# A change to a kernel

A Trainium2 kernel in raw Bass. Each change is traced through the code before it is run; then its result is given, and at the end why.

## The inputs

From the reference program:

~~~python
kernel_name = 'mk_adj_resnorm_d2_adj_r2_a782b7'
_drawn_inputs = setup_inputs
def setup_inputs(seed: int=0):
    np.random.seed(seed)
    _w = jnp.asarray
    def _rec_inputs():
        import jax
        import jax.numpy as jnp
        _gk = jax.random.key(seed)
        x = -0.0002928 + 1 * jax.random.normal(jax.random.fold_in(_gk, 1), (2048, 512), jnp.float32)
        _a = jax.random.bernoulli(jax.random.fold_in(_gk, 2), 0.00390625, (2048, 2048))
        _af = _a.astype(jnp.float32)
        adj = _af
        return (x, adj)
    x, adj = _rec_inputs()
    def _L0_gnn_setup():
        import jax, jax.numpy as jnp
        import numpy as np
        N = 2048
        D_IN = 512
        H = 16
        DH = D_IN // H
        ALPHA = 0.2
        MASK_VAL = -65500.0
        key = jax.random.key(seed)
        ks = jax.random.split(key, 7)
        x = jax.random.normal(ks[0], (N, D_IN), dtype=jnp.float32)
        adj = jax.random.randint(ks[1], (N, N), 0, 2).astype(jnp.float32)
        s = 1.0 / np.sqrt(D_IN)
        W_seq = jax.random.normal(ks[2], (D_IN, D_IN), dtype=jnp.float32) * s
        a1 = jax.random.normal(ks[3], (DH,), dtype=jnp.float32) / np.sqrt(DH)
        a2 = jax.random.normal(ks[4], (DH,), dtype=jnp.float32) / np.sqrt(DH)
        W_out = jax.random.normal(ks[5], (D_IN, D_IN), dtype=jnp.float32) * s
        b_out = jax.random.normal(ks[6], (D_IN,), dtype=jnp.float32) * 0.01
        return {'x': x, 'adj': adj, 'W_seq': W_seq, 'a1': a1, 'a2': a2, 'W_out': W_out, 'b_out': b_out}
    _L0_gnn_all = _L0_gnn_setup()
    _L0_gnn_in = {k: v for k, v in _L0_gnn_all.items() if k in ('W_seq', 'a1', 'a2', 'W_out', 'b_out')}
    del _L0_gnn_all
    def _L1_gnn_setup():
        import jax, jax.numpy as jnp
        import numpy as np
        N = 4096
        D = 512
        def adjacent_mat(adj):
            adj = adj + jnp.eye(adj.shape[0], dtype=adj.dtype)
            deg = jnp.sum(adj, axis=1)
            dinv = jnp.where(deg > 0, deg ** (-0.5), 0.0).astype(adj.dtype)
            return dinv[:, None] * adj * dinv[None, :]
        key = jax.random.key(seed)
        k1, k2 = jax.random.split(key)
        x = jax.random.normal(k1, (N, D), dtype=jnp.float32)
        Coefficient2 = 1e-08 * jnp.ones((N, N), dtype=jnp.float32)
        A = jax.random.uniform(k2, (N, N), dtype=jnp.float32)
        return {'x': x, 'Coefficient2': Coefficient2, 'A': A}
    _L1_gnn_all = _L1_gnn_setup()
    _L1_gnn_in = {k: v for k, v in _L1_gnn_all.items() if k in ()}
    del _L1_gnn_all
    return {'x': x, 'adj': adj, 'L0_gnn_W_seq': _L0_gnn_in['W_seq'], 'L0_gnn_a1': _L0_gnn_in['a1'], 'L0_gnn_a2': _L0_gnn_in['a2'], 'L0_gnn_W_out': _L0_gnn_in['W_out'], 'L0_gnn_b_out': _L0_gnn_in['b_out']}
def setup_inputs(seed=0):
    import zlib
    import numpy as np
    out = dict(_drawn_inputs(seed))
    spreads = {}
    factors = {}
    for name, (base, spread) in spreads.items():
        noise = np.random.default_rng([zlib.crc32(name.encode()), seed]).standard_normal(out[name].shape)
        drawn = base * np.exp(spread * noise) if base else spread * noise
        out[name] = jnp.asarray(drawn.astype(out[name].dtype))
    for name, factor in factors.items():
        out[name] = (out[name] * factor).astype(out[name].dtype)
    return out
~~~

## The kernel

This version passes the check below. Parts that the changes do not touch are left out, as marked.

~~~python
import concourse.bass as bass
from concourse import mybir
from contextlib import ExitStack
N, D, H = 2048, 512, 16
P = 128
NB = N // P
KB = D // P
DH = D // H
C = DH + 1
CH = 512
IPB = 4
NG = NB // IPB
VC = 2 * C
GC = 2 * VC
IW = GC
WIDE = IPB - 1
NACT = 11
NDVE = NB - NACT
NACT0 = 9
NDVE0 = NB - NACT0
LOW = 2.0 ** 11
VLOW = 2.0 ** 7
VSCALE = 64.0
EPS = 1e-5
ALPHA = 0.2
fp32 = mybir.dt.float32
fp16 = mybir.dt.float16
# ... lines 28 to 32 left out
ALU = mybir.AluOpType
ACT = mybir.ActivationFunctionType
AX = mybir.AxisListType
MASK8 = 8.0
ADJ8 = 136.0
ADJ1 = -2.0 ** -6
S_SCALE = -2.0 ** -5
STEEP = 2.0 ** 40
QCUTS = [0, 4, 8, 12, 15, NB]
Q = len(QCUTS) - 1
EARLY = KB - 1
FIRST = 6
SEQ_BANK = [0, 1, 3, 4, 5, 6] + [b % 2 for b in range(FIRST, NB)]
SUM_BANK, S_BANK, AB_BANK = 2, 3, 7
RQ = 4
XCUTS = [0, 1, 2, 4, 8, 12, NB]
QUADS = [(0, 0), (1, 1), (0, 1), (1, 0), (2, 2), (0, 2), (2, 0), (1, 2), (2, 1)]
UNITS = [(4 * R + i, c) for R, c in QUADS for i in range(4)]
NU = len(UNITS)
KEPT = 3 * NB // 4
S_AT = 5
def build(nc, x, x_turned, adj_turned, w_seq, a1, a2, w_out, b_out, out):
    ctx = ExitStack()
    with ctx:
        def sb(name, shape, dt):
            return ctx.enter_context(nc.sbuf_tensor(name, shape, dt))
        def sem(name):
            return ctx.enter_context(nc.semaphore(name))
        K = 1024
        NST = 4
        adjT = sb("adjT", [P, NB, N], u8)
        S8 = sb("S8", [P, NB, N], u8)
        big = sb("big", [P, 64 * K], u8)
        seq = sb("seq", [P, NB, H, C], fp32)
# ... lines 67 to 70 left out
        Wt = sb("Wt", [P, NB, 2, C], fp32)
# ... lines 72 to 74 left out
        vv = sb("vv", [P, 2, NB, H], fp32)
# ... lines 76 to 82 left out
        ones16 = sb("ones16", [H, P], fp32)
# ... lines 84 to 94 left out
        VN = NB * GC
        vals = room[:, 0:2 * VN].rearrange("p (s b c) -> p s b c", s=2, b=NB)
# ... lines 97 to 103 left out
        xT = seq[:, :, :, :].rearrange("p b h c -> p b (h c)")[:, :, 0:D].rearrange("p b (k i) -> p b k i", k=KB)
        W = rows[:, 1, :].rearrange("p (k n) -> p k n", k=KB)
# ... lines 106 to 108 left out
        z16 = big[:, 0:32 * K].bitcast(fp16).rearrange("p (b s n) -> p b s n", b=NB, s=2)
        r16 = big[:, 32 * K:64 * K].bitcast(fp16).rearrange("p (b s n) -> p b s n", b=NB, s=2)
        WO = big[:, 32 * K:40 * K].bitcast(fp32).rearrange("p (k n) -> p k n", k=KB)
# ... lines 112 to 122 left out
        psum = ctx.enter_context(nc.psum_tensor("pb", [P, 8, CH], fp32))
        pb = [psum[:, k, :] for k in range(8)]
        def sums(k, part):
            return bass.AP(psum, (NG * k) * CH + part * C, [[8 * CH, P], [CH, NG], [IW, IPB], [1, C]])
        def wide_low(k):
            return bass.AP(psum, (NG * k) * CH + VC, [[8 * CH, P], [CH, NG], [IW, WIDE], [1, VC]])
        def last_low(k):
            return psum[:, NG * k:NG * (k + 1), WIDE * IW + VC:WIDE * IW + VC + C]
        def by_bank(t):
            return t.rearrange("p (g i) c -> p g i c", g=NG)
        a_dram = nc.dram_tensor("a_rows", (H, N), fp32, kind="Internal").ap()
        w_in = [sem(f"w_in{k}") for k in range(KB)]
        a12_in = sem("a12_in")
        bias_in = sem("bias_in")
        x_in = [sem(f"x_in{k}") for k in range(len(XCUTS) - 1)]
        adj_in = [sem(f"adj_in{k}") for k in range(NST)]
        consts = sem("consts")
        ones_in = sem("ones_in")
        wmul = sem("wmul")
        wmul1 = sem("wmul1")
        wab_ok = sem("wab_ok")
        seq_mm = sem("seq_mm")
        seq_ok = sem("seq_ok")
        ab_mm = sem("ab_mm")
        ab_ok = sem("ab_ok")
# ... lines 148 to 169 left out
        act_masked = sem("act_masked")
        dve_cmp = sem("dve_cmp")
# ... lines 172 to 174 left out
        weighted_ok = sem("weighted_ok")
        high_ok = sem("high_ok")
        vals_ok = sem("vals_ok")
# ... lines 178 to 194 left out
        hT_ok = sem("hT_ok")
# ... lines 196 to 214 left out
        p2_sum = sem("p2_sum")
        p2_part = sem("p2_part")
        o_ok = sem("o_ok")
        out_done = [sem(f"out_done{k}") for k in range(2)]
        block = ctx.enter_context(nc.Block())
        near_v = adj_turned.rearrange("(b p) n -> b p n", p=P)
        x_v = x.rearrange("(b p) n -> b p n", p=P)
        out_v = out.rearrange("(b p) n -> b p n", p=P)
        def times_a(engine, s, done):
            engine.tensor_tensor(wtmp[:, s, :, :].rearrange("p k (h d) -> p (k h) d", d=DH),
                                 W.rearrange("p k (h d) -> p (k h) d", d=DH),
                                 a12[:, s, :].unsqueeze(1).broadcast_to((P, KB * H, DH)),
                                 ALU.mult).then_inc(done, 1)
        def bank_of(n):
            return (2 * n + 4) % 8
        @block.sync
        def _(sp):
            def load_x(q):
                b0, b1 = XCUTS[q], XCUTS[q + 1]
                sp.dma_start(xT[:, b0:b1, :, :].rearrange("p b k i -> p b (k i)"), x_turned[:, b0:b1, :])\
                  .then_inc(x_in[q], 16)
            load_x(0)
            for k in range(KB):
                sp.dma_start(W[:, k, :], w_seq[k * P:(k + 1) * P, :]).then_inc(w_in[k], 16)
            sp.dma_start(a12[:, 0, :], a1.rearrange("(o d) -> o d", o=1).broadcast_to((P, DH))).then_inc(a12_in, 16)
            sp.dma_start(a12[:, 1, :], a2.rearrange("(o d) -> o d", o=1).broadcast_to((P, DH))).then_inc(a12_in, 16)
            for q in range(1, len(XCUTS) - 1):
                load_x(q)
            for b in range(NB):
                if b >= NST:
                    sp.wait_ge(near_ok, b - NST + 1)
                sp.dma_start(stage[:, b % NST, :], near_v[b]).then_inc(adj_in[b % NST], 16)
            sp.dma_start(S8[:, 0:KEPT, 3 * CH:], adjT[:, 0:KEPT, 3 * CH:]).then_inc(kept_ok, 16)
            sp.wait_ge(near_ok, NB)
            sp.dma_start(S8[:, KEPT:, :], adjT[:, KEPT:, :]).then_inc(kept_ok, 16)
            sp.wait_ge(seq_mm, NB)
            for q in range(RQ):
                at = slice(q * (N // RQ), (q + 1) * (N // RQ))
                sp.dma_start(rows[:, 1, at], a_dram[1:2, at].broadcast_to((P, N // RQ))).then_inc(rows_in[1], 16)
            for h in range(H - 2):
                if h == 0:
                    sp.wait_ge(first_masked, NG)
                else:
                    sp.wait_ge(masked, NB * h)
                for q in range(RQ):
                    at = slice(q * (N // RQ), (q + 1) * (N // RQ))
                    if q:
                        sp.wait_ge(rows_in[h % 2], 16 * (RQ * (h // 2 + 1) + q))
                    sp.dma_start(rows[:, h % 2, at], a_dram[h + 2:h + 3, at].broadcast_to((P, N // RQ)))\
                      .then_inc(rows_in[h % 2], 16)
            sp.wait_ge(group_done, NG * H)
            sp.dma_start(WO, w_out.rearrange("(k p) n -> p k n", p=P)).then_inc(wo_in, 16)
            sp.dma_start(bias, b_out.rearrange("(o d) -> o d", o=1).broadcast_to((P, D))).then_inc(bias_in, 16)
            sp.wait_ge(group_done, NG * (H + 1))
            for b in range(NB):
                if b >= 2:
                    sp.wait_ge(elu_ok, b - 1)
                sp.dma_start(xres[:, b % 2, :], x_v[b]).then_inc(xres_in[b % 2], 16)
            for b in range(NB):
                sp.wait_ge(o_ok, b + 1)
                sp.dma_start(out_v[b], o_sb[:, b % 2, :]).then_inc(out_done[b % 2], 16)
            for k in range(2):
                sp.wait_ge(out_done[k], 16 * NB // 2)
        @block.gpsimd
        def _(pool):
# ... lines 280 to 324 left out
            for n in range(2 * NB):
# ... lines 326 to 328 left out
                pool.wait_ge(mv_ok, n + 1)
                pool.tensor_scalar(rstd[:, s:s + 1], mv[:, s, 1:2], 1.0, EPS, ALU.mult, ALU.add).then_inc(var_ok, 1)
                pool.wait_ge(var_ok, n + 1)
                pool.tensor_tensor(rstd[:, s:s + 1], rstd[:, s:s + 1], chalf[:, 0:1], ALU.pow).then_inc(rstd_ok, 1)
        @block.scalar
        def _(act):
            def near(b):
                act.wait_ge(adj_in[b % NST], 16 * (b // NST + 1))
                act.activation(adjT[:, b, :].bitcast(fp8), stage[:, b % NST, :], ACT.Copy, scale=ADJ1,
                               accum_out=rsum[:, b:b + 1], saturate=False).then_inc(near_ok, 1)
            def seq_out(b):
                act.wait_ge(seq_mm, b + 1)
                act.activation(seq[:, b, :, 0:DH], pb[SEQ_BANK[b]][:, :].rearrange("p (h d) -> p h d", h=H),
                               ACT.Copy).then_inc(seq_ok, 1)
            def compare(slot, t, h):
                act.activation(masks[:, slot, t, :].bitcast(i8), rows[:, 1 - slot, :], ACT.Relu,
                               bias=steepb[:, t, bass.ds(h, 1)], scale=STEEP).then_inc(act_masked, 1)
            def late(k, heads):
                act.wait_ge(group_done, (heads + 1) * NG)
                act.wait_ge(low_read, heads)
                act.activation(by_bank(Rl[:, :, :])[:, :, 0:WIDE, :], wide_low(k), ACT.Copy, scale=1.0 / VLOW).then_inc(low_ok, 1)
                act.activation(by_bank(Rl[:, :, :])[:, :, WIDE, C:VC], last_low(k), ACT.Copy, scale=1.0 / VLOW).then_inc(low_ok, 1)
            def last_late(k, g):
                act.wait_ge(group_done, H * NG + g + 1)
                act.activation(by_bank(Rl[:, :, :])[:, g, 0:WIDE, :], wide_low(k)[:, g, :, :], ACT.Copy, scale=1.0 / VLOW).then_inc(low_ok, 1)
                act.activation(Rl[:, IPB * g + WIDE, C:VC], last_low(k)[:, g, :], ACT.Copy, scale=1.0 / VLOW).then_inc(low_ok, 1)
            for b in range(3):
                near(b)
            act.wait_ge(abrow_mm, 4)
            act.activation(abrow, pb[AB_BANK][:, :], ACT.Copy).then_inc(abrow_ok, 1)
            act.wait_ge(abrow_ok, 1)
            for c in range(4):
                act.dma_start(a_dram[:, c * CH:(c + 1) * CH], abrow[2 * H * c:2 * H * c + H, :]).then_inc(arow_out, 16)
            for b in range(FIRST):
                seq_out(b)
            act.wait_ge(arow_out, 64)
            for q in range(RQ):
                at = slice(q * (N // RQ), (q + 1) * (N // RQ))
                act.dma_start(rows[:, 0, at], a_dram[0:1, at].broadcast_to((P, N // RQ))).then_inc(rows_in[0], 16)
            near(3)
            near(4)
            seq_out(6)
            near(5)
            seq_out(7)
            near(6)
            act.wait_ge(e_in, 1)
            act.activation(vv[:, 0, :, :], bcol[:, :, :], ACT.Exp).then_inc(e_ok, 1)
            act.activation(vv[:, 1, :, :], bcol[:, :, :], ACT.Exp, scale=ALPHA).then_inc(e_ok, 1)
            act.activation(up[:, :, :], Wt[:, :, 0, 0:H], ACT.Exp, scale=ALPHA - 1.0).then_inc(e_ok, 1)
            near(7)
            seq_out(8)
            near(8)
            act.wait_ge(rows_in[0], 16 * RQ)
            compare(1, 0, 0)
            seq_out(9)
            near(9)
            near(10)
            seq_out(10)
            compare(1, 1, 0)
            near(11)
            seq_out(11)
            near(12)
            compare(1, 2, 0)
            near(13)
            seq_out(12)
            near(14)
            seq_out(13)
            near(15)
            seq_out(14)
            compare(1, 3, 0)
            compare(1, 4, 0)
            seq_out(15)
            act.wait_ge(sums_mm, 4)
            act.activation(sums16, pb[SUM_BANK][:, :], ACT.Copy).then_inc(sums_ok, 1)
            for t in range(5, NACT0):
                compare(1, t, 0)
            act.wait_ge(near_ok, NB)
            def head(h, k, next_rows):
                act.wait_ge(rows_in[(k + 1) % 2], next_rows)
                for t in range(NACT):
                    compare(k, t, h + 1)
            act.wait_ge(group_done, NG)
            head(0, 0, 16 * RQ)
            with act.Fori(0, H // 2 - 1) as hp:
                for k, h0 in ((1, 1), (0, 2)):
                    late(1 - k, hp * 2 + h0)
                    head(hp * 2 + h0, k, hp * (16 * RQ) + 16 * RQ * (1 + (h0 + 1) // 2))
            late(0, H - 1)
            act.wait_ge(low_read, H)
            for g in range(NG):
                last_late(1, g)
            def turn(b, count, k0, k1):
                act.wait_ge(h_turned, count)
                if b >= 2:
                    act.wait_ge(o_mm, b - 1)
                act.activation(hT[:, b % 2, k0:k1, :],
                               pb[b % 2][:, k0 * P:k1 * P].rearrange("p (k n) -> p k n", k=k1 - k0),
                               ACT.Copy).then_inc(hT_ok, 1)
            def expo(b):
                act.wait_ge(t_ok, b + 1)
# ... lines 429 to 431 left out
            def z_high(b):
                act.wait_ge(x1_ok, b + 1)
                act.activation(z16[:, b, 0, :], x1[:, b, :], ACT.Copy, scale=dinv[:, b:b + 1]).then_inc(z_hi_ok, 1)
            def lowpart(n, dst):
                act.wait_ge(lo32_ok, n + 1)
                act.activation(dst, t3[:, n % 2, :], ACT.Copy, scale=LOW).then_inc(part_ok, 1)
# ... lines 438 to 462 left out
        def _(dve):
# ... lines 464 to 480 left out
            def maximum():
                ab_v = pb[AB_BANK][:, :].rearrange("p (m c s h) -> p c m s h", m=4, c=4, s=2)
                dve.wait_ge(ab_mm, 1)
                dve.tensor_copy(up[:, :, :].rearrange("p (c m) h -> p c m h", c=4), ab_v[:, :, :, 0, :]).then_inc(ab_ok, 1)
                dve.tensor_copy(bcol[:, :, :].rearrange("p (c m) h -> p c m h", c=4), ab_v[:, :, :, 1, :]).then_inc(ab_ok, 1)
                dve.wait_ge(ab_ok, 2)
                dve.tensor_reduce(bmaxp[:, :], bcol[:, :, :].rearrange("p b h -> p h b"), axis=AX.X,
                                  op=ALU.max).then_inc(bmax_p, 1)
                dve.tensor_scalar(negb[:, :, :], bcol[:, :, :], -1.0, None, ALU.mult).then_inc(prep, 1)
                dve.tensor_scalar(steepb[:, :, :], bcol[:, :, :], STEEP, None, ALU.mult).then_inc(prep, 1)
            def top_of():
                dve.wait_ge(top_turned, 1)
                dve.tensor_reduce(top[:, 0:1], pb[AB_BANK][0:H, 0:P], axis=AX.X, op=ALU.max).then_inc(top_ok, 1)
                dve.wait_ge(top_ok, 1)
                dve.tensor_scalar(top[:, 1:1 + H], ident[0:H, 0:H], top[:, 0:1], None, ALU.mult).then_inc(top_ok, 1)
            def less_max():
                dve.wait_ge(top_mm, 1)
                dve.tensor_copy(bmax[:, :], pb[AB_BANK][:, P:P + H]).then_inc(bmax_ok, 1)
                dve.wait_ge(bmax_ok, 1)
                bm = bmax[:, :].unsqueeze(1).broadcast_to((P, NB, H))
                dve.wait_ge(prep, 2)
                dve.tensor_tensor(bcol[:, :, :], bcol[:, :, :], bm, ALU.subtract).then_inc(prep, 1)
                dve.tensor_tensor(Wt[:, :, 0, 0:H], up[:, :, :], bm, ALU.add).then_inc(prep, 1)
                dve.wait_ge(prep, 4)
                dve.tensor_scalar(Wt[:, :, 0, 0:H], Wt[:, :, 0, 0:H], 0.0, None, ALU.max).then_inc(e_in, 1)
# ... lines 506 to 514 left out
            def cut(slot, t):
                m = masks[:, slot, t, :].bitcast(u32)
                dve.tensor_tensor(m, m, adjT[:, t, :].bitcast(u32), ALU.bitwise_and).then_inc(masked, 1)
            def s_outs(n0, n1):
                for n in range(n0, n1):
                    s_out(n)
            def whole_rows(t0, t1):
                for t in range(t0, t1):
                    own_compare(1, NACT0 + t, 0)
            def empties(c):
                dve.wait_ge(fill_mm, c + 1)
                dve.tensor_scalar(fill[:, c, :], pb[S_BANK + c][:, :], 0.0, ADJ8, ALU.is_equal, ALU.mult)\
                   .then_inc(fill_ok, 1)
            def filled(c):
                at = slice(c * CH, (c + 1) * CH)
                a = adjT[:, :, at].bitcast(u32)
                dve.wait_ge(fill_ok, c + 1)
                dve.tensor_tensor(a, a, fill[:, c, :].bitcast(u32).unsqueeze(1).broadcast_to((P, NB, CH // 4)),
                                  ALU.bitwise_or).then_inc(near_full, 1)
            def first_cut(c):
                at = slice(c * CH, (c + 1) * CH)
                m = masks[:, 1, :, at].bitcast(u32)
                dve.wait_ge(near_full, c + 1)
                dve.tensor_tensor(m, m, adjT[:, :, at].bitcast(u32), ALU.bitwise_and).then_inc(first_masked, 1)
            maximum()
            top_of()
            less_max()
            s_outs(0, 4)
            dve.wait_ge(e_ok, 3)
            for kind, sign in ((0, 1.0), (1, -1.0)):
                dve.tensor_scalar(vv[:, kind, :, :], vv[:, kind, :, :], sign * VSCALE * VLOW, None,
                                  ALU.mult).then_inc(scal_ok, 1)
            dve.wait_ge(rows_in[0], 16 * RQ)
            whole_rows(0, 3)
            s_outs(4, 16)
            whole_rows(3, 5)
            s_outs(16, NU)
            whole_rows(5, NDVE0)
            dve.wait_ge(s_ok, NU)
            dve.wait_ge(kept_ok, 32)
            for c in range(NG):
                empties(c)
                filled(c)
                if c == 2:
                    dve.wait_ge(act_masked, NACT0)
                    dve.wait_ge(dve_cmp, NDVE0)
                    first_cut(0)
            for c in range(1, NG):
                first_cut(c)
            dve.wait_ge(deg_mm, 1)
            row_sums = pb[AB_BANK][:, 0:NB].rearrange("p (m c) -> p c m", m=4)
            dve.tensor_tensor(deg[:, :].rearrange("p (c m) -> p c m", c=4), row_sums,
                              rsum[:, :].rearrange("p (c m) -> p c m", c=4), ALU.add).then_inc(deg_sum, 1)
            dve.tensor_scalar(full[:, :].rearrange("p (c m) -> p c m", c=4), row_sums, 0.0, 1.0 / ADJ1,
                              ALU.is_lt, ALU.mult).then_inc(prep, 1)
            dve.wait_ge(deg_sum, 1)
            dve.tensor_scalar(deg[:, :], deg[:, :], 0.5 / ADJ1, 1.0, ALU.mult, ALU.add).then_inc(deg_r, 1)
            def s_pair(r, k):
                n = NU + 2 * r
                row, col = slice(3 * CH, N), slice(r * P, (r + 1) * P)
                dve.wait_ge(s_turned, n + 2)
                dve.tensor_tensor(S8[:, r, row].bitcast(fp8), pb[NG * k + 2][:, :], S8[:, r, row].bitcast(fp8),
                                  ALU.add, saturate=False).then_inc(s_ok, 1)
                dve.tensor_tensor(S8[:, KEPT:, col].bitcast(fp8), pb[NG * k + 3][:, :].rearrange("p (j n) -> p j n", j=4),
                                  S8[:, KEPT:, col].bitcast(fp8), ALU.add, saturate=False).then_inc(s_ok, 1)
            def s_corner(k):
                dve.wait_ge(s_turned, 4 * NB)
                for i in range(4):
                    at = S8[:, KEPT + i, 3 * CH:].bitcast(fp8)
                    dve.tensor_tensor(at, pb[NG * k + i][:, :], at, ALU.add, saturate=False).then_inc(s_ok, 1)
            def slot_step(slot, s, h, acts, cmps, nact=NACT):
                own = s < NB - nact
                if own:
                    own_compare(slot, nact + s, h)
                dve.wait_ge(act_masked, acts + (s + 1))
                cut(slot, s)
                if own:
                    dve.wait_ge(dve_cmp, cmps + (s + 1))
                    cut(slot, nact + s)
            def weighted(h):
                dve.tensor_tensor(Wt[:, :, :, :], seq[:, :, bass.ds(h, 1), :].broadcast_to((P, NB, 2, C)),
                                  vv[:, :, :, bass.ds(h, 1)].rearrange("p k b o -> p b k o").broadcast_to((P, NB, 2, C)),
                                  ALU.mult).then_inc(weighted_ok, 1)
            def high(slot, heads):
                dve.wait_ge(weighted_ok, heads)
                dve.tensor_scalar(vals[:, slot, :, 0:VC], Wt[:, :, :, :].rearrange("p b k c -> p b (k c)"), 1.0 / VLOW,
                                  None, ALU.mult).then_inc(high_ok, 1)
            def rest(slot, heads):
                dve.wait_ge(high_ok, heads)
                dve.scalar_tensor_tensor(vals[:, slot, :, VC:GC], vals[:, slot, :, 0:VC], -VLOW,
                                         Wt[:, :, :, :].rearrange("p b k c -> p b (k c)"),
      ALU.mult, ALU.add).then_inc(vals_ok, 1)
            def joined(k, heads):
                dve.wait_ge(group_done, (heads + 1) * NG)
                dve.wait_ge(low_ok, 2 * heads)
                dve.wait_ge(hid_ok, heads)
                dve.tensor_tensor(by_bank(Nm[:, :, :]), sums(k, 1), by_bank(Rl[:, :, C:VC]), ALU.add).then_inc(joined_ok, 1)
            def scaled(h, heads):
                dve.wait_ge(joined_ok, heads)
                dve.tensor_tensor(Nm[:, :, :], Nm[:, :, :], up[:, :, bass.ds(h, 1)].broadcast_to((P, NB, C)),
                                  ALU.mult).then_inc(scaled_ok, 1)
            def lows(heads):
                dve.wait_ge(scaled_ok, heads)
                wide = by_bank(Nm[:, :, :])[:, :, 0:WIDE, :]
                dve.tensor_tensor(wide, wide, by_bank(Rl[:, :, 0:C])[:, :, 0:WIDE, :], ALU.add).then_inc(low_read, 1)
            def whole(k, heads):
                dve.wait_ge(low_read, heads + 1)
                dve.tensor_tensor(by_bank(Nm[:, :, :]), sums(k, 0), by_bank(Nm[:, :, :]), ALU.add).then_inc(banks_read, 1)
            def inverse(heads):
                dve.wait_ge(banks_read, heads + 2)
                dve.reciprocal(recip[:, :], Nm[:, :, DH]).then_inc(recip_ok, 1)
            def divided(h, heads):
                dve.wait_ge(recip_ok, heads)
                dve.tensor_tensor(hid[:, :, bass.ds(h * DH, DH)], Nm[:, :, 0:DH],
                                  recip[:, :].unsqueeze(2).broadcast_to((P, NB, DH)), ALU.mult).then_inc(hid_ok, 1)
            def values(h, slot, made):
                weighted(h)
                high(slot, made)
                rest(slot, made)
            def finish_and_values(h, heads, slot):
                dve.wait_ge(vals_ok, heads)
                weighted(h + 1)
                joined(slot, heads - 1)
                high(slot, heads)
                scaled(h - 1, heads - 1)
                rest(slot, heads)
                lows(heads - 1)
                whole(slot, heads - 1)
                inverse(heads - 1)
                divided(h - 1, heads - 1)
            def head(h):
                k = h % 2
                dve.wait_ge(rows_in[(k + 1) % 2], 16 * RQ * (1 + (h + 1) // 2))
                for s in range(NACT):
                    slot_step(k, s, h + 1, NACT0 + NACT * h, NDVE0 + NDVE * h)
                    if s == S_AT and 1 <= h <= KEPT:
                        s_pair(h - 1, 1 - k)
                    if s == S_AT and h == KEPT + 1:
                        s_corner(1 - k)
            dve.wait_ge(vals_ok, 1)
            dve.wait_ge(near_ok, NB)
            values(1, 1, 1)
            head(0)
            for h in range(1, H - 1):
                finish_and_values(h, h + 1, 1 - h % 2)
                head(h)
            def last_group(g, h, k):
# ... lines 662 to 668 left out
                dve.tensor_tensor(Nm[:, blocks, :], Nm[:, blocks, :], up[:, blocks, h:h + 1].broadcast_to((P, IPB, C)),
                                  ALU.mult).then_inc(last_sums, 1)
                dve.wait_ge(last_sums, 3 * g + 2)
                wide = slice(IPB * g, IPB * g + WIDE)
                dve.tensor_tensor(Nm[:, wide, :], Nm[:, wide, :], Rl[:, wide, 0:C], ALU.add).then_inc(last_sums, 1)
                dve.wait_ge(last_sums, 3 * g + 3)
                dve.tensor_tensor(Nm[:, blocks, :], sums(k, 0)[:, g, :, :], Nm[:, blocks, :], ALU.add)\
# ... lines 676 to 751 left out
            for b in range(NB):
# ... lines 753 to 761 left out
                dve.scalar_tensor_tensor(t, pb[bank_of(n)][:, :], full[:, b:b + 1], part, ALU.mult, ALU.add)\
                   .then_inc(p2_sum, 1)
                dve.wait_ge(p2_sum, n + 1)
                stat(n, t)
            scale_out(NB - 1)
        @block.tensor
        def _(pe):
            i8m = ident8[:, :]
            pe.sem_inc(group_done, NG)
            def project(b, k0, k1):
                bank = pb[SEQ_BANK[b]]
                if k0 == 0 and b in XCUTS and b < FIRST:
                    pe.wait_ge(x_in[XCUTS.index(b)], 16)
                if k0 == 0 and b >= FIRST:
                    pe.wait_ge(seq_ok, b - FIRST + 1 if b < FIRST + 2 else b - 1)
                for k in range(k0, k1):
                    if b == 0:
                        pe.wait_ge(w_in[k], 16)
                    last = pe.matmul(bank[:, :], xT[:, b, k, :], W[:, k, :], start=(k == 0), stop=(k == KB - 1))
                if k1 == KB:
                    last.then_inc(seq_mm, 1)
            def add_rows(b0, b1):
                pe.wait_ge(near_ok, b1)
                for b in range(b0, b1):
                    for c in range(4):
                        last = pe.matmul(pb[SUM_BANK][2 * H * c:2 * H * (c + 1), :], ones8[:, :].bitcast(fp8),
                                         adjT[:, b, c * CH:(c + 1) * CH].bitcast(fp8), start=(b == 0), stop=(b == NB - 1))
                        if b == NB - 1:
                            last.then_inc(sums_mm, 1)
            def turn(bank, src, r, c):
                diagonal = r // 4 == c
                for j in range(4):
                    last = pe.matmul(bank[:, j * P:(j + 1) * P], src[:, 4 * c + j, r * P:(r + 1) * P].bitcast(fp8), i8m,
                                     start=(j == 0), stop=(j == 3 and not diagonal), skip_group_check=True)
                if diagonal:
                    last = pe.matmul(bank[:, (r % 4) * P:(r % 4 + 1) * P], i8m, ident_s[:, :],
                                     start=False, stop=True, skip_group_check=True)
                last.then_inc(s_turned, 1)
            def turns(n0, n1):
                if n0 == 0:
                    pe.wait_ge(seq_ok, FIRST)
                for n in range(n0, n1):
                    if n >= 4:
                        pe.wait_ge(s_ok, n - 3)
                    turn(pb[S_BANK + n % 4], adjT, *UNITS[n])
            for b in range(FIRST):
                project(b, 0, KB)
            pe.wait_ge(wab_ok, 2)
            for q, b in enumerate(XCUTS[:-1]):
                if b >= FIRST:
                    pe.wait_ge(x_in[q], 16)
            for k in range(KB):
                for c in range(4):
# ... lines 815 to 818 left out
            project(6, 0, 2)
            pe.wait_ge(consts, 8)
            pe.wait_ge(abrow_ok, 1)
            for m in range(4):
# ... lines 823 to 827 left out
            pe.wait_ge(bmax_p, 1)
            pe.transpose(pb[AB_BANK][0:H, 0:P], bmaxp[:, :], ident[:, :]).then_inc(top_turned, 1)
            project(7, 0, 2)
            pe.wait_ge(top_ok, 2)
            pe.matmul(pb[AB_BANK][:, P:P + H], ones16[:, :], top[:, 1:1 + H], start=True, stop=True).then_inc(top_mm, 1)
            project(7, 2, KB)
            add_rows(0, 4)
            turns(0, 4)
            project(8, 0, KB)
            project(9, 0, KB)
            add_rows(4, 8)
            turns(4, 8)
            project(10, 0, KB)
            turns(8, 16)
            project(11, 0, KB)
# ... lines 843 to 847 left out
            project(13, 2, KB)
            turns(24, 28)
            project(14, 0, 2)
            turns(28, 32)
            project(14, 2, KB)
            turns(32, NU)
            project(15, 0, KB)
            add_rows(12, NB)
            pe.wait_ge(sums_ok, 1)
            pe.wait_ge(s_ok, NU)
            for c in range(4):
                pe.matmul(pb[S_BANK + c][:, :], pick[:, c, :], sums16, start=True, stop=True).then_inc(fill_mm, 1)
            pe.wait_ge(bmax_ok, 1)
            for m in range(4):
                last = pe.matmul(pb[AB_BANK][:, 4 * m:4 * m + 4], sums16[:, m * P:(m + 1) * P], pick[:, :, 0],
                                 start=(m == 0), stop=(m == 3), skip_group_check=True)
            last.then_inc(deg_mm, 1)
            pe.wait_ge(seq_ok, NB)
            def gate(bank, clear):
                pe.matmul(bank[:, CH - 1:CH], adjT[:, 0, 0:2 * P].bitcast(fp16), adjT[:, 0, 0:2].bitcast(fp16),
                          start=clear, stop=True, skip_group_check=True)
            def s_pair(r, k):
                pe.wait_ge(banks_read, r + 3)
                pe.wait_ge(kept_ok, 32)
                turn(pb[NG * k + 2], S8, r, 3)
                for j in range(4):
                    last = pe.matmul(pb[NG * k + 3][:, j * P:(j + 1) * P],
                                     S8[:, r, (KEPT + j) * P:(KEPT + j + 1) * P].bitcast(fp8), i8m,
                                     start=(j == 0), stop=(j == 3), skip_group_check=True)
                last.then_inc(s_turned, 1)
            def s_corner(k):
                pe.wait_ge(banks_read, KEPT + 3)
                for i in range(4):
                    turn(pb[NG * k + i], S8, KEPT + i, 3)
            def head(h):
                k = h % 2
                slot = 1 - k
                pe.wait_ge(vals_ok, h + 1)
                pe.wait_ge(banks_read, h + 1)
                if h == 1:
                    pe.wait_ge(deg_r, 1)
                if h == KEPT + 2:
                    pe.wait_ge(s_ok, 4 * NB)
                for g in range(NG):
                    bank = pb[NG * k + g]
                    if h == 0:
                        pe.wait_ge(near_full, g + 1)
                    if g == 2 and 2 <= h <= KEPT + 1:
                        pe.wait_ge(s_ok, NU + 2 * (h - 1))
                    gate(bank, True)
                    for i in range(IPB):
                        ib = IPB * g + i
                        at = i * IW
                        if i < WIDE:
                            into = bank[:, at:at + GC].rearrange("p (s c) -> p s c", s=2)[:, :, C:VC]
                        else:
                            into = bank[:, at + C:at + C + VC].rearrange("p (s c) -> p s c", s=2)
                        for jb in range(NB):
                            pe.matmul(into, adjT[:, jb, ib * P:(ib + 1) * P].bitcast(fp8),
                                      vals[:, k, jb, 0:GC].rearrange("p (s c) -> p s c", s=2)[:, :, C:VC],
                                      start=False, stop=False, skip_group_check=True)
                if h > 0:
                    pe.wait_ge(masked, NB * h)
                    gate(pb[NG * k], False)
                for g in range(NG):
                    bank = pb[NG * k + g]
                    if h == 0:
                        pe.wait_ge(first_masked, g + 1)
                        gate(bank, False)
                    for i in range(IPB):
                        ib = IPB * g + i
                        for jb in range(NB):
                            mask = masks[:, slot, jb, ib * P:(ib + 1) * P]
                            if i < WIDE:
                                last = pe.matmul(bank[:, i * IW:i * IW + GC], mask.bitcast(fp8), vals[:, k, jb, 0:GC],
                                                 start=False, stop=(jb == NB - 1), skip_group_check=True)
                            else:
                                pe.matmul(bank[:, i * IW:i * IW + VC], mask.bitcast(fp8), vals[:, k, jb, 0:VC],
                                          start=False, stop=False, skip_group_check=True)
                                last = pe.matmul(bank[:, i * IW:i * IW + VC], mask.bitcast(fp8w), vals[:, k, jb, VC:GC],
                                                 start=False, stop=(jb == NB - 1), skip_group_check=True)
                    last.then_inc(group_done, 1)
                    if g == 0 and 1 <= h <= KEPT:
                        s_pair(h - 1, 1 - k)
                    if g == 0 and h == KEPT + 1:
                        s_corner(1 - k)
# ... lines 934 to 945 left out
            pe.wait_ge(banks_read, 2 + (H - 1))
            pe.wait_ge(hid_ok, 1 + EARLY * P // DH)
            for b in range(2):
                turn_h(b, 0, EARLY)
            pe.wait_ge(wo_in, 16)
            for b in range(2):
                pe.wait_ge(hT_ok, b + 1)
                project_out(b, 0, EARLY)
            pe.wait_ge(hid_ok, 1 + H)
            for b in range(2):
                turn_h(b, EARLY, KB)
            for b in range(NB):
                if 2 <= b + 1 < NB:
                    pe.wait_ge(hT_ok, b + 2)
                    turn_h(b + 1, 0, KB)
                pe.wait_ge(hT_ok, b + 3)
                if b >= 2:
                    pe.wait_ge(t_ok, b - 1)
                project_out(b, EARLY if b < 2 else 0, KB)
            def term(n, s, jb, left, right):
                b = n % NB
                last = pe.matmul(pb[bank_of(n) + s][:, :], left[:, jb, b * P:(b + 1) * P].bitcast(fp8),
                                 right[:, jb, s, :], start=(jb == 0), stop=(jb == NB - 1))
                if jb == NB - 1:
                    last.then_inc(p2_mm if s == 0 else p2_mm_low, 1)
            def two_products(n, left, right, ready):
                if n >= 3:
                    pe.wait_ge(p2_sum, n - 2)
                for jb in range(NB):
                    pe.wait_ge(part_ok, ready + jb + 1)
                    for m in (n, n + 1):
                        term(m, 1, jb, left, right)
                        term(m, 0, jb, left, right)
            def product(n, left, right):
                if n >= 4:
                    pe.wait_ge(p2_sum, n - 3)
                for s in (1, 0):
                    for jb in range(NB):
                        term(n, s, jb, left, right)
            two_products(0, S8, z16, 0)
            pe.wait_ge(t_ok, NB)
            for n in range(2, NB):
                product(n, S8, z16)
            two_products(NB, adjT, r16, NB)
            for n in range(NB + 2, 2 * NB):
                product(n, adjT, r16)
_INS = ["x", "L0_gnn_W_seq", "L0_gnn_a1", "L0_gnn_a2", "L0_gnn_W_out", "L0_gnn_b_out"]
def kernel(**inputs):
    import numpy as _np
    import concourse.bacc as _bacc
# ... lines 996 to 999 left out
    for name in _INS:
        a = _np.ascontiguousarray(inputs[name])
        arrays[f"in_{name}"] = a
        args.append(nc.dram_tensor(f"in_{name}", a.shape, _mybir.dt.from_np(a.dtype), kind="ExternalInput").ap())
    out = nc.dram_tensor("out_0", (N, D), fp32, kind="ExternalOutput").ap()
    turned = _np.ascontiguousarray(arrays["in_x"].reshape(NB, P, KB, P).transpose(3, 0, 2, 1)).reshape(P, NB, D)
    arrays["in_x_turned"] = turned
    args.insert(1, nc.dram_tensor("in_x_turned", turned.shape, fp32, kind="ExternalInput").ap())
    near = _np.ascontiguousarray(_np.asarray(inputs["adj"]).T)
    arrays["in_adj_turned"] = near
    args.insert(2, nc.dram_tensor("in_adj_turned", near.shape, fp32, kind="ExternalInput").ap())
# ... lines 1011 to 1014 left out
~~~

## The check

Each version is built for the chip and then run in the instruction-level simulator with its race detector on. The run must end, and the outputs must be finite and agree with the reference within bounds. A version can fail by a data race, a semaphore race, a deadlock, NaN or inf, wrong values, a read of memory that it has not written, or a refusal by the build. The simulator fills memory that was never written with NaN and refuses most reads of bytes that still belong to an earlier tile.

## Change 1, to the kernel above

~~~diff
--- before.py
+++ after.py
@@ -16,8 +16,10 @@
 WIDE = IPB - 1
 NACT = 11
 NDVE = NB - NACT
-NACT0 = 9
+NACT0 = 7
 NDVE0 = NB - NACT0
+NACT1 = 14
+NDVE1 = NB - NACT1
 LOW = 2.0 ** 11
 VLOW = 2.0 ** 7
 VSCALE = 64.0
@@ -38,11 +40,12 @@
 ADJ1 = -2.0 ** -6
 S_SCALE = -2.0 ** -5
 STEEP = 2.0 ** 40
-QCUTS = [0, 4, 8, 12, 15, NB]
+QCUTS = [0, 4, 8, 12]
 Q = len(QCUTS) - 1
 EARLY = KB - 1
-FIRST = 6
-SEQ_BANK = [0, 1, 3, 4, 5, 6] + [b % 2 for b in range(FIRST, NB)]
+FIRST = 7
+WARM = 7
+SEQ_BANK = [0, 1, 3, 4, 5, 6, 2] + [b % 2 for b in range(FIRST, NB)]
 SUM_BANK, S_BANK, AB_BANK = 2, 3, 7
 RQ = 4
 XCUTS = [0, 1, 2, 4, 8, 12, NB]
@@ -220,6 +223,10 @@
         near_v = adj_turned.rearrange("(b p) n -> b p n", p=P)
         x_v = x.rearrange("(b p) n -> b p n", p=P)
         out_v = out.rearrange("(b p) n -> b p n", p=P)
+        def load_x(engine, q):
+            b0, b1 = XCUTS[q], XCUTS[q + 1]
+            engine.dma_start(xT[:, b0:b1, :, :].rearrange("p b k i -> p b (k i)"), x_turned[:, b0:b1, :])\
+                  .then_inc(x_in[q], 16)
         def times_a(engine, s, done):
             engine.tensor_tensor(wtmp[:, s, :, :].rearrange("p k (h d) -> p (k h) d", d=DH),
                                  W.rearrange("p k (h d) -> p (k h) d", d=DH),
@@ -229,17 +236,12 @@
             return (2 * n + 4) % 8
         @block.sync
         def _(sp):
-            def load_x(q):
-                b0, b1 = XCUTS[q], XCUTS[q + 1]
-                sp.dma_start(xT[:, b0:b1, :, :].rearrange("p b k i -> p b (k i)"), x_turned[:, b0:b1, :])\
-                  .then_inc(x_in[q], 16)
-            load_x(0)
             for k in range(KB):
                 sp.dma_start(W[:, k, :], w_seq[k * P:(k + 1) * P, :]).then_inc(w_in[k], 16)
             sp.dma_start(a12[:, 0, :], a1.rearrange("(o d) -> o d", o=1).broadcast_to((P, DH))).then_inc(a12_in, 16)
             sp.dma_start(a12[:, 1, :], a2.rearrange("(o d) -> o d", o=1).broadcast_to((P, DH))).then_inc(a12_in, 16)
-            for q in range(1, len(XCUTS) - 1):
-                load_x(q)
+            for q in range(4, len(XCUTS) - 1):
+                load_x(sp, q)
             for b in range(NB):
                 if b >= NST:
                     sp.wait_ge(near_ok, b - NST + 1)
@@ -352,14 +354,19 @@
                 act.wait_ge(group_done, H * NG + g + 1)
                 act.activation(by_bank(Rl[:, :, :])[:, g, 0:WIDE, :], wide_low(k)[:, g, :, :], ACT.Copy, scale=1.0 / VLOW).then_inc(low_ok, 1)
                 act.activation(Rl[:, IPB * g + WIDE, C:VC], last_low(k)[:, g, :], ACT.Copy, scale=1.0 / VLOW).then_inc(low_ok, 1)
-            for b in range(3):
-                near(b)
+            for q in range(4):
+                load_x(act, q)
+            near(0)
+            near(1)
             act.wait_ge(abrow_mm, 4)
             act.activation(abrow, pb[AB_BANK][:, :], ACT.Copy).then_inc(abrow_ok, 1)
+            seq_out(0)
+            seq_out(1)
             act.wait_ge(abrow_ok, 1)
             for c in range(4):
                 act.dma_start(a_dram[:, c * CH:(c + 1) * CH], abrow[2 * H * c:2 * H * c + H, :]).then_inc(arow_out, 16)
-            for b in range(FIRST):
+            near(2)
+            for b in range(2, 7):
                 seq_out(b)
             act.wait_ge(arow_out, 64)
             for q in range(RQ):
@@ -367,48 +374,46 @@
                 act.dma_start(rows[:, 0, at], a_dram[0:1, at].broadcast_to((P, N // RQ))).then_inc(rows_in[0], 16)
             near(3)
             near(4)
-            seq_out(6)
-            near(5)
             seq_out(7)
-            near(6)
             act.wait_ge(e_in, 1)
             act.activation(vv[:, 0, :, :], bcol[:, :, :], ACT.Exp).then_inc(e_ok, 1)
             act.activation(vv[:, 1, :, :], bcol[:, :, :], ACT.Exp, scale=ALPHA).then_inc(e_ok, 1)
             act.activation(up[:, :, :], Wt[:, :, 0, 0:H], ACT.Exp, scale=ALPHA - 1.0).then_inc(e_ok, 1)
+            near(5)
+            near(6)
+            seq_out(8)
             near(7)
-            seq_out(8)
+            seq_out(9)
             near(8)
+            near(9)
+            seq_out(10)
+            near(10)
             act.wait_ge(rows_in[0], 16 * RQ)
             compare(1, 0, 0)
-            seq_out(9)
-            near(9)
-            near(10)
-            seq_out(10)
-            compare(1, 1, 0)
             near(11)
             seq_out(11)
             near(12)
-            compare(1, 2, 0)
+            compare(1, 1, 0)
+            seq_out(12)
             near(13)
-            seq_out(12)
             near(14)
             seq_out(13)
             near(15)
+            compare(1, 2, 0)
             seq_out(14)
             compare(1, 3, 0)
-            compare(1, 4, 0)
-            seq_out(15)
             act.wait_ge(sums_mm, 4)
             act.activation(sums16, pb[SUM_BANK][:, :], ACT.Copy).then_inc(sums_ok, 1)
-            for t in range(5, NACT0):
+            seq_out(15)
+            for t in range(4, NACT0):
                 compare(1, t, 0)
             act.wait_ge(near_ok, NB)
-            def head(h, k, next_rows):
+            def head(h, k, next_rows, nact=NACT):
                 act.wait_ge(rows_in[(k + 1) % 2], next_rows)
-                for t in range(NACT):
+                for t in range(nact):
                     compare(k, t, h + 1)
             act.wait_ge(group_done, NG)
-            head(0, 0, 16 * RQ)
+            head(0, 0, 16 * RQ, NACT1)
             with act.Fori(0, H // 2 - 1) as hp:
                 for k, h0 in ((1, 1), (0, 2)):
                     late(1 - k, hp * 2 + h0)
@@ -536,6 +541,20 @@
                 m = masks[:, 1, :, at].bitcast(u32)
                 dve.wait_ge(near_full, c + 1)
                 dve.tensor_tensor(m, m, adjT[:, :, at].bitcast(u32), ALU.bitwise_and).then_inc(first_masked, 1)
+            def last_values():
+                b0 = QCUTS[-1]
+                dve.wait_ge(seq_ok, NB)
+                dve.memset(seq[:, b0:, :, DH:C], 1.0).then_inc(ones_in, 1)
+                dve.wait_ge(ones_in, Q + 1)
+                w, hi = Wt[:, b0:, :, :], vals[:, 0, b0:, 0:VC]
+                dve.tensor_tensor(w, seq[:, b0:, 0:1, :].broadcast_to((P, NB - b0, 2, C)),
+                                  vv[:, :, b0:, 0:1].rearrange("p k b o -> p b k o").broadcast_to((P, NB - b0, 2, C)),
+                                  ALU.mult).then_inc(weighted_ok, 1)
+                dve.wait_ge(weighted_ok, 1)
+                dve.tensor_scalar(hi, w.rearrange("p b k c -> p b (k c)"), 1.0 / VLOW, None, ALU.mult).then_inc(high_ok, 1)
+                dve.wait_ge(high_ok, 1)
+                dve.scalar_tensor_tensor(vals[:, 0, b0:, VC:GC], hi, -VLOW, w.rearrange("p b k c -> p b (k c)"),
+                                         ALU.mult, ALU.add).then_inc(vals_ok, 1)
             maximum()
             top_of()
             less_max()
@@ -547,19 +566,20 @@
             dve.wait_ge(rows_in[0], 16 * RQ)
             whole_rows(0, 3)
             s_outs(4, 16)
-            whole_rows(3, 5)
+            whole_rows(3, 6)
             s_outs(16, NU)
-            whole_rows(5, NDVE0)
+            whole_rows(6, NDVE0)
             dve.wait_ge(s_ok, NU)
             dve.wait_ge(kept_ok, 32)
-            for c in range(NG):
+            empties(0)
+            filled(0)
+            last_values()
+            for c in range(1, NG):
                 empties(c)
                 filled(c)
-                if c == 2:
-                    dve.wait_ge(act_masked, NACT0)
-                    dve.wait_ge(dve_cmp, NDVE0)
-                    first_cut(0)
-            for c in range(1, NG):
+            dve.wait_ge(act_masked, NACT0)
+            dve.wait_ge(dve_cmp, NDVE0)
+            for c in range(NG):
                 first_cut(c)
             dve.wait_ge(deg_mm, 1)
             row_sums = pb[AB_BANK][:, 0:NB].rearrange("p (m c) -> p c m", m=4)
@@ -596,11 +616,11 @@
                                   vv[:, :, :, bass.ds(h, 1)].rearrange("p k b o -> p b k o").broadcast_to((P, NB, 2, C)),
                                   ALU.mult).then_inc(weighted_ok, 1)
             def high(slot, heads):
-                dve.wait_ge(weighted_ok, heads)
+                dve.wait_ge(weighted_ok, heads + 1)
                 dve.tensor_scalar(vals[:, slot, :, 0:VC], Wt[:, :, :, :].rearrange("p b k c -> p b (k c)"), 1.0 / VLOW,
                                   None, ALU.mult).then_inc(high_ok, 1)
             def rest(slot, heads):
-                dve.wait_ge(high_ok, heads)
+                dve.wait_ge(high_ok, heads + 1)
                 dve.scalar_tensor_tensor(vals[:, slot, :, VC:GC], vals[:, slot, :, 0:VC], -VLOW,
                                          Wt[:, :, :, :].rearrange("p b k c -> p b (k c)"),
       ALU.mult, ALU.add).then_inc(vals_ok, 1)
@@ -632,7 +652,7 @@
                 high(slot, made)
                 rest(slot, made)
             def finish_and_values(h, heads, slot):
-                dve.wait_ge(vals_ok, heads)
+                dve.wait_ge(vals_ok, heads + 1)
                 weighted(h + 1)
                 joined(slot, heads - 1)
                 high(slot, heads)
@@ -645,13 +665,16 @@
             def head(h):
                 k = h % 2
                 dve.wait_ge(rows_in[(k + 1) % 2], 16 * RQ * (1 + (h + 1) // 2))
-                for s in range(NACT):
-                    slot_step(k, s, h + 1, NACT0 + NACT * h, NDVE0 + NDVE * h)
+                acts = NACT0 + NACT1 + NACT * (h - 1) if h else NACT0
+                cmps = NDVE0 + NDVE1 + NDVE * (h - 1) if h else NDVE0
+                nact = NACT if h else NACT1
+                for s in range(nact):
+                    slot_step(k, s, h + 1, acts, cmps, nact)
                     if s == S_AT and 1 <= h <= KEPT:
                         s_pair(h - 1, 1 - k)
                     if s == S_AT and h == KEPT + 1:
                         s_corner(1 - k)
-            dve.wait_ge(vals_ok, 1)
+            dve.wait_ge(vals_ok, 2)
             dve.wait_ge(near_ok, NB)
             values(1, 1, 1)
             head(0)
@@ -773,7 +796,7 @@
                 if k0 == 0 and b in XCUTS and b < FIRST:
                     pe.wait_ge(x_in[XCUTS.index(b)], 16)
                 if k0 == 0 and b >= FIRST:
-                    pe.wait_ge(seq_ok, b - FIRST + 1 if b < FIRST + 2 else b - 1)
+                    pe.wait_ge(seq_ok, 2 if b < FIRST + 2 else b - 1)
                 for k in range(k0, k1):
                     if b == 0:
                         pe.wait_ge(w_in[k], 16)
@@ -804,7 +827,10 @@
                     if n >= 4:
                         pe.wait_ge(s_ok, n - 3)
                     turn(pb[S_BANK + n % 4], adjT, *UNITS[n])
-            for b in range(FIRST):
+            pe.wait_ge(consts, 3)
+            for n in range(WARM):
+                pe.matmul(pb[AB_BANK][:, 0:P], ones16[:, :], ones16[:, :], start=True, stop=True)
+            for b in range(FIRST - 1):
                 project(b, 0, KB)
             pe.wait_ge(wab_ok, 2)
             for q, b in enumerate(XCUTS[:-1]):
@@ -831,9 +857,10 @@
             pe.wait_ge(top_ok, 2)
             pe.matmul(pb[AB_BANK][:, P:P + H], ones16[:, :], top[:, 1:1 + H], start=True, stop=True).then_inc(top_mm, 1)
             project(7, 2, KB)
+            project(8, 0, KB)
+            pe.wait_ge(seq_ok, FIRST)
             add_rows(0, 4)
             turns(0, 4)
-            project(8, 0, KB)
             project(9, 0, KB)
             add_rows(4, 8)
             turns(4, 8)
@@ -851,12 +878,13 @@
             turns(28, 32)
             project(14, 2, KB)
             turns(32, NU)
-            project(15, 0, KB)
             add_rows(12, NB)
+            project(15, 0, 2)
             pe.wait_ge(sums_ok, 1)
             pe.wait_ge(s_ok, NU)
             for c in range(4):
                 pe.matmul(pb[S_BANK + c][:, :], pick[:, c, :], sums16, start=True, stop=True).then_inc(fill_mm, 1)
+            project(15, 2, KB)
             pe.wait_ge(bmax_ok, 1)
             for m in range(4):
                 last = pe.matmul(pb[AB_BANK][:, 4 * m:4 * m + 4], sums16[:, m * P:(m + 1) * P], pick[:, :, 0],
@@ -882,7 +910,7 @@
             def head(h):
                 k = h % 2
                 slot = 1 - k
-                pe.wait_ge(vals_ok, h + 1)
+                pe.wait_ge(vals_ok, h + 2)
                 pe.wait_ge(banks_read, h + 1)
                 if h == 1:
                     pe.wait_ge(deg_r, 1)
@@ -968,12 +996,12 @@
                                  right[:, jb, s, :], start=(jb == 0), stop=(jb == NB - 1))
                 if jb == NB - 1:
                     last.then_inc(p2_mm if s == 0 else p2_mm_low, 1)
-            def two_products(n, left, right, ready):
+            def together(n, count, left, right, ready):
                 if n >= 3:
-                    pe.wait_ge(p2_sum, n - 2)
+                    pe.wait_ge(p2_sum, n - 4 + count)
                 for jb in range(NB):
                     pe.wait_ge(part_ok, ready + jb + 1)
-                    for m in (n, n + 1):
+                    for m in range(n, n + count):
                         term(m, 1, jb, left, right)
                         term(m, 0, jb, left, right)
             def product(n, left, right):
@@ -982,11 +1010,12 @@
                 for s in (1, 0):
                     for jb in range(NB):
                         term(n, s, jb, left, right)
-            two_products(0, S8, z16, 0)
+            pe.wait_ge(hT_ok, NB + 2)
+            together(0, 3, S8, z16, 0)
             pe.wait_ge(t_ok, NB)
-            for n in range(2, NB):
+            for n in range(3, NB):
                 product(n, S8, z16)
-            two_products(NB, adjT, r16, NB)
+            together(NB, 2, adjT, r16, NB)
             for n in range(NB + 2, 2 * NB):
                 product(n, adjT, r16)
 _INS = ["x", "L0_gnn_W_seq", "L0_gnn_a1", "L0_gnn_a2", "L0_gnn_W_out", "L0_gnn_b_out"]
~~~

### Trace

1. Hunks in diff order.
 - Constants: NACT0 9→7 (NDVE0 9); new NACT1 14, NDVE1 2. QCUTS ends at 12 (Q=3). FIRST 7, WARM 7, SEQ_BANK[6]=2.
 - `load_x` takes an engine; q 0..3 go to the scalar queue, 4..5 stay on sync. Touches xT and x_in.
 - Scalar program: near, seq_out and compare reordered; `head` gains nact.
 - Vector: `last_values` writes seq, Wt and vals slot 0, blocks 12..15; touches ones_in, weighted_ok, high_ok, vals_ok. first_cut moved later; counts shifted.
 - PE: warm matmuls in bank 7; project(6) without seq_ok; waits of project changed; project(8) and project(15) moved; vals_ok h+2.
 - Tail: `together(0, 3, ...)` adds banks 0,1; waits hT_ok 18.

2. x loads. XCUTS gives six pieces: q=0..3 cover blocks 0..7, q=4,5 cover 8..15. Each is loaded once with its own x_in. PE waits x_in[0..3] at b=0,1,2,4. For b=8 and 12 the loop `if b >= FIRST: pe.wait_ge(x_in[q], 16)` waits. Block 6 lies in the piece awaited at b=4. Every read is covered.

3. Is seq_out(0) now too early, given that xT shares bytes with seq? It follows `act.wait_ge(abrow_mm, 4)`, which is the end of the row products, and its own wait is seq_mm 1. Block 0 of xT has no later reader in the printed lines. It writes only block 0's row.

4. Projection banks.
 - b=6 goes to bank 2, first use, so no wait is needed.
 - b=7 goes to bank 1 and waits seq_ok 2, so seq_out(1) is done. b=8 goes to bank 0, also seq_ok 2.
 - b=9 waits 8 (seq_out(7), bank 1); b=15 waits 14 (seq_out(13), bank 1).
 - Could add_rows start in bank 2 while the scalar engine reads block 6? `pe.wait_ge(seq_ok, FIRST)` now stands before add_rows(0, 4), with FIRST=7, which includes seq_out(6). turns(0,4) in banks 3..6 come after it.

5. Deadlock walk.
 - The scalar engine reaches seq_out(6), which needs project(6)'s end. That end is in omitted lines, but before them PE waits only consts 8 and abrow_ok 1, the latter already given.
 - e_in needs top_mm, which PE gives after project(7, 0, 2) (seq_ok 2). It is reachable.
 - seq_out(8) needs project(8), now before add_rows. seq_out(9) needs project(9): in front stand near_ok 4 and turns(0,4). near(7) precedes it.
 - seq_out(10) needs add_rows(4,8) (near_ok 8) and turns(4,8), the last waiting s_ok 4, which is s_outs(0, 4).
 - seq_out(11) needs turns(8,16), up to s_ok 12: the vector engine gives it in s_outs(4,16) after whole_rows(0,3), whose rows_in[0] DMA was issued before near(3).
 - seq_out(13), (14): project(14) waits seq_ok 13. Nothing later on the scalar queue is needed.
 - sums_mm 4 comes from add_rows(12,NB), moved ahead of project(15). near(15) is earlier. sums_ok then frees the fill matmuls, project(15,2,KB) and seq_out(15). The cycle that the old order would have made does not exist here.

6. Split project(15, 0, 2) and (2, KB): the group in bank 1 stays open while fills write banks 3..6. The second part uses start=(k==0), false for k=2,3, so it adds. `start` clears only its own bank, by the Trainium skill's page on PSUM.

7. Warm matmuls: lhsT and rhs are ones16 [16,128], output [128,128] in bank 7, overwritten by the row products on the same engine. `pe.wait_ge(consts, 3)` should cover ones16's write; that write is in lines 280 to 324 and is not visible. consts reached 8 in the old code without PE, so a hang is not indicated.

8. last_values data.
 - seq blocks 12..15: waits seq_ok 16, hence seq_mm 16, so xT's readers are finished before the column DH memset.
 - vv was scaled on the same engine with no scal_ok wait here. `dve.wait_ge(s_ok, NU)` waits for later vector instructions, so the queue being strict FIFO puts the scaling behind it.
 - Wt was read by the scalar Exp for `up`; e_ok 3 was awaited. Blocks below 12 belong to the earlier producer, so the bytes are disjoint.
 - Shapes: seq (P,4,1,C) broadcasts to (P,4,2,C); vv (P,2,4,1) turned to (P,4,2,1). They match `weighted` with four blocks. Memset, product, high part and rest are each separated by ones_in, weighted_ok 1 and high_ok 1.

9. Counts. weighted_ok and high_ok: last_values makes 1, values(1) makes 2, and `high(slot, 1)` waits 2. vals_ok: one from first_values plus one here; the next vector increment comes after `dve.wait_ge(vals_ok, 2)`. finish_and_values(1, 2) waits 3. PE head 15 waits 17 = 2 + 15 values. These close.

10. ones_in gets increments from two engines. Its own wait, Q+1 = 4, needs all three earlier ones plus this one. Could a wait of 3 inside first_values be met by the vector increment? Nothing printed makes the vector engine wait for block 8..11's values before its memset. Whether first_values waits on ones_in at all, and how, is left out. This stays open as a risk, not a finding.

11. Mask counts. Head 0 compares: scalar t=0,1,2,3 then 4..6, seven. Vector whole_rows 3+3+3 = 9, in slots 7..15. `act_masked` 7 and `dve_cmp` 9 are awaited before first_cut(0). Next head: scalar 14, vector 2; s=0 waits act_masked 8, s=13 waits 21; own slots 14, 15; dve_cmp 10, 11. Sixteen cuts, matching masked NB*h. h=1: acts 21, cmps 11. h=14: acts 21+143 = 164, and the scalar engine made 7+14+13·11 = 164 before it. Correct.

12. Reuse of rows[:, 0] waits first_masked 4, behind all head-0 compares. Head 0's adjacency matmuls wait near_full g+1, and its gate reads columns 0..255, quarter 0. Bank 3's empties(0) read ends before near_full 4. Bank 2's read ends at sums_ok; banks 0,1 at seq_ok NB.

13. Tail: bank_of(0..2) = 4, 6, 0, so banks 4..7 and 0,1. turn increments hT_ok: four for b=0,1 and fourteen for the rest, 18 = NB + 2. That frees banks 0,1. project_out's banks are not shown; the old code already ran banks 4..7 before `t_ok` NB. If it used 0,1 it would meet the turned blocks there, so 2,3 seem likely. product(3) in banks 2,3 stays behind t_ok NB. together(16,2) waits p2_sum 14, the same as before; product(4) waits 1 for bank 4.

14. Forecast. No printed line fails: bank reuse, counts and progress all close. The riskiest new access is the vector memset of seq in xT's bytes, closed by `dve.wait_ge(seq_ok, NB)`. The residual risks are ones_in shared with an unseen waiter (a semaphore race) and consts 3. The version is expected to pass.

Verdict before the run: it passes the check (chance of passing: 70 in 100).

### Result

The version failed with a semaphore race.

~~~text
SemaphoreRace: DVE (I-1250) increments semaphore 117:ones_in from 3 to 4 and is not ordered after Pool (I-296)'s wait for it >= 1, which can be met by Pool (I-294) (incremented it to 1) and also by this update: on hardware the wait may pass after either.
~~~

## Trying a fix

Step 10 found this as an open risk: DVE I-1250, the memset in `last_values`, raises `ones_in` from 3 to 4 unordered after Pool I-296's wait for 1, which I-294 meets. The memset needs its own semaphore, `last_ones`; waiting for Pool instead would serialise disjoint blocks.

~~~diff
--- before.py
+++ after.py
@@ -142,4 +142,5 @@
         consts = sem("consts")
         ones_in = sem("ones_in")
+        last_ones = sem("last_ones")
         wmul = sem("wmul")
         wmul1 = sem("wmul1")
@@ -545,6 +546,6 @@
                 b0 = QCUTS[-1]
                 dve.wait_ge(seq_ok, NB)
-                dve.memset(seq[:, b0:, :, DH:C], 1.0).then_inc(ones_in, 1)
-                dve.wait_ge(ones_in, Q + 1)
+                dve.memset(seq[:, b0:, :, DH:C], 1.0).then_inc(last_ones, 1)
+                dve.wait_ge(last_ones, 1)
                 w, hi = Wt[:, b0:, :, :], vals[:, 0, b0:, 0:VC]
                 dve.tensor_tensor(w, seq[:, b0:, 0:1, :].broadcast_to((P, NB - b0, 2, C)),
~~~

`ones_in` loses its vector increment, and `last_ones` has one increment and one wait, both on the vector engine, so no foreign count can meet either. Blocks 0..11 still reach head 1 through the wait for `vals_ok` 2. The patch costs one more semaphore. Remaining risks are faults hidden by this one: `consts` 3 against the unseen write of `ones16`, the vector reads of `vv`, and the unshown banks of the tail. Chance of passing: 77 in 100.

The patched version passed the check.

The run confirms that moving the memset's increment and its wait to `last_ones` removes the race and that nothing behind it fails this check; the patched version was not run on a chip. The patch cures the fault: `ones_in` has no vector increment left, and `last_ones` has one increment and one wait on one engine. It gives up no overlap and no part of the change, only one more semaphore. The try's sentence on blocks 0..11 rests on left-out lines, in which the first increment of `vals_ok` is made. The pass agrees with it, but the printed code alone does not show it.

## Why change 1 failed

A wait for at least a count is safe from an increment that it does not count, and that could meet it in place of one that it counted, only if that increment is ordered after the wait, or after the increments that the wait counted. The message names the missing order after the wait; the memset met neither condition. Pool's wait for 1 and the increment that meets it stand in left-out lines, and only the message shows them. Before the change no printed vector line incremented `ones_in`.

On a chip the engines run unsynchronised, so an early pass is possible in principle. Whether data would suffer is unclear. If Pool's wait only guards its own memset on the same partitions, each Q7 core serves its own partitions, and the Trainium skill's GPSIMD page reports stale reads only across different cores.

The trace in hindsight. Step 10 reached the right place and left it: "This stays open as a risk, not a finding." It had even noted that nothing printed makes the vector engine wait for block 8..11's values before its memset. It asked only about a wait of 3, not about the lower thresholds, and let the unprinted lines leave the question open.

The printed diff argued otherwise. `dve.wait_ge(ones_in, Q + 1)` implies `Q` earlier increments, and the vector engine's printed code before the change neither incremented nor awaited `ones_in`. Increments made once per piece of `QCUTS` would likely come with waits at 1, 2 and 3, each of which the new producer could meet. Step 14 then ranked the memset's bytes as the riskiest access and put the semaphore second. Its statement "No printed line fails" was false: the memset's increment of `ones_in` is a printed line, although the wait that it can meet is not.

Step 8's argument for the scaling of `vv` holds. Queue order alone would not make the result visible, but the step also names `dve.wait_ge(s_ok, NU)`, met by increments attached to later vector instructions that complete after the scaling. The patched version keeps those reads as they were and passed. The counts in steps 9, 11 and 13 recompute correctly.

To carry over. When a change adds an increment to a semaphore from another engine, list every wait on it that does not count the new increment. For each, ask what orders the new increment after the wait, or after the increments that the wait counted; either order is enough. A final wait for the full total, placed after the new increment, does not order that increment.
